# A change to a kernel

A Trainium2 kernel in raw Bass. Each change is traced through the code before it is run; then its result is given, and at the end why.

## The inputs

From the reference program:

~~~python
kernel_name = 'mk_flamingo_gated_d4_seqx_r8_5169d8'
~~~

The reference program's inputs, by name, type and shape:

~~~text
x: float32 [8, 128, 128]
ctx_1024: float32 [8, 128, 128]
g_xattn: float32 [4]
g_ffn: float32 [4]
L0_xattn_Wi_w: float32 [8, 384]
L0_xattn_Wi_b: float32 [8]
L0_xattn_Wf_w: float32 [8, 384]
L0_xattn_Wf_b: float32 [8]
L0_xattn_gn_w: float32 [128]
L0_xattn_gn_b: float32 [128]
L0_ffn_Wg: float32 [128, 8]
L0_ffn_W_in: float32 [8, 128, 512]
L0_ffn_W_out: float32 [8, 256, 128]
L1_xattn_W: float32 [128, 256]
L1_xattn_b: float32 [128]
L1_ffn_w_gate: float32 [384, 128]
L1_ffn_w_up: float32 [384, 128]
L1_ffn_w_down: float32 [128, 384]
L2_xattn_Wk1: float32 [16, 128, 8]
L2_xattn_Wv1: float32 [16, 128, 8]
L2_xattn_Wq1: float32 [16, 128, 8]
L2_xattn_Wo1: float32 [128, 128]
L2_xattn_bo1: float32 [128]
L2_xattn_Wk2: float32 [16, 128, 8]
L2_xattn_Wv2: float32 [16, 128, 8]
L2_xattn_Wq2: float32 [16, 128, 8]
L2_xattn_Wo2: float32 [128, 128]
L2_xattn_bo2: float32 [128]
L2_xattn_Wf: float32 [128, 128]
L2_xattn_bf: float32 [128]
L2_xattn_g1: float32 [128]
L2_xattn_b1: float32 [128]
L2_xattn_g2: float32 [128]
L2_xattn_b2: float32 [128]
L2_xattn_g3: float32 [128]
L2_xattn_b3: float32 [128]
L2_ffn_router_w: float32 [8, 128]
L2_ffn_w13: float32 [8, 128, 512]
L2_ffn_w2: float32 [8, 256, 128]
L3_xattn_Wq: float32 [128, 128]
L3_xattn_bq: float32 [128]
L3_xattn_Wk: float32 [128, 128]
L3_xattn_bk: float32 [128]
L3_xattn_Wv: float32 [128, 128]
L3_xattn_bv: float32 [128]
L3_xattn_Wo: float32 [128, 128]
L3_xattn_bo: float32 [128]
L3_ffn_gate_W: float32 [128, 8]
L3_ffn_W1: float32 [8, 128, 64]
L3_ffn_b1: float32 [8, 64]
L3_ffn_W2: float32 [8, 64, 128]
L3_ffn_b2: float32 [8, 128]
L3_ffn_Ws1: float32 [128, 64]
L3_ffn_bs1: float32 [64]
L3_ffn_Ws2: float32 [64, 128]
L3_ffn_bs2: float32 [128]
L3_ffn_route_scale: float32 []
~~~

## The kernel

This version passes the check below. Parts that the changes do not touch are left out, as marked.

~~~python
from contextlib import ExitStack
import concourse.bass as bass
from concourse import mybir
F32 = mybir.dt.float32
F16 = mybir.dt.float16
BF16 = mybir.dt.bfloat16
ALU = mybir.AluOpType
ACT = mybir.ActivationFunctionType
AX = mybir.AxisListType
NB = 8
P = 128
D = 128
NE = 8
F = 256
CAP = 320
I1 = 384
H0, D0 = 8, 16
HA, DA = 16, 8
SLOT0, SLOTA = 64, 32
PSUM_BANKS, BANK = 8, 512
MASKED = -1.0e30
MAGIC = 12582912.0
QMAX = 32767.0
QMAX4 = 7.0
FPS = 2
HALF = 4
NORMS = {"x0_norm": 1e-5, "x0_group": 1e-5, "x1_norm": 1e-5, "x1_out": 1e-5, "f1_down": 1e-5, "a_wo": 1e-6,
         "b_wo": 1e-6, "b_f": 1e-6, "b_last": 1e-5, "x3_norm": 1e-5, "c_wo": 1e-5}
NORM_OF = {"x0_z": "x0_norm", "f0_z": "x0_group", "x1_z": "x1_norm", "f1_z": "x1_out", "x2_z": "f1_down",
           "a_norm": "a_wo", "b_norm": "b_wo", "b_last": "b_f", "f2_z": "b_last", "x3_z": "x3_norm", "f3_z": "c_wo"}
Z_STAGES = ("x0_z", "f0_z", "x1_z", "f1_z", "x2_z", "f2_z", "x3_z", "f3_z")
T_STAGES = tuple(s[:2] + "_t" for s in Z_STAGES)
ATT = ["stack", "max", "again", "exp", "av", "back", "wt"]
CHAINS = {
    "n0": ["x0_norm", "x0_z", "x0_t", "x0_gate"],
    "fg": ["x0_forget"],
    "s0": ["split0"],
    "w1": ["w1"],
    "w8": ["w8"],
    "x0": ["x0_split", "x0_stack", "x0_score", "x0_cut", "x0_value", "x0_group", "f0_z", "f0_t"],
    "r0": ["f0_route"],
    "rt": ["router"],
    "s2": ["split2"],
    "f0": ["f0_up", "f0_cut", "f0_down"],
    "so": ["split_out"],
    "x1": ["x1_norm", "x1_z", "x1_t", "x1_out", "f1_z", "f1_t"],
    "q1": ["f1_scale"],
    "u1": ["f1_up"],
# ... lines 49 to 56 left out
BATCHES = [(b, b, b // HALF) for b in range(NB)]
EXPERTS = [((e, g), e, g) for g in range(FPS) for e in range(NE)]
HALVES = [(g, 0, g) for g in range(FPS)]
ITEMS = {
# ... lines 61 to 65 left out
START = {
    "x0_norm": -6.97, "x0_z": -3.11, "x0_t": -1.76, "x0_gate": -0.54,
    "x0_forget": 13.47,
    "split0": 18.08,
    "w1": 26.45,
    "w8": 22.32,
    "x0_split": 12.8, "x0_stack": 13.8, "x0_score": 14.8, "x0_cut": 15.8, "x0_value": 16.8, "x0_group": 17.8,
    "f0_z": 18.8, "f0_t": 20.98,
    "f0_route": 28.19,
    "router": 33.32,
    "split2": 28.54,
    "f0_up": 30.5, "f0_cut": 31.0, "f0_down": 33.1,
    "split_out": 54.81,
# ... lines 79 to 94 left out
PERIOD = {"n0": 1.0, "s0": 0.79, "w8": 1.1, "x0": 1.0, "s2": 1.07, "f0": 2.0,
          "so": 0.5, "x1": 0.49, "u1": 0.62, "x2": 1.26, "f2": 1.95, "x3": 1.44}
GAP = {"f0": 7.63, "x1": 11.6, "x2": 0.94, "r2": 6.75, "f2": 7.64, "x3": 2.18, "r3": 5.17}
def schedule():
    steps = []
    for phase, names in CHAINS.items():
        for s, name in enumerate(names):
            for item, turn, half in ITEMS.get(phase, [(0, 0, 0)]):
                place = START[name] + turn * PERIOD.get(phase, 0.0) + half * GAP.get(phase, 0.0)
                steps.append((place, -s, name, item))
    return [("setup", 0)] + [(name, item) for _, _, name, item in sorted(steps, key=lambda step: step[:2])]
UNITS = {
    "setup": ["ctx0", "ctx1", "gate_w"], "w1": ["u"], "w8": ["u"], "router": ["u"],
    "x0_forget": ["csum", "at", "m"], "x0_stack": ["qk", "am"], "x0_score": ["e0", "e1", "s0", "s1"],
    "x0_value": ["u"], "f0_route": ["logit", "cum", "total"], "x1_out": ["u"], "f1_scale": ["t", "b"],
    "f1_up": ["up", "gate"], "f1_gate": ["t", "b"], "f1_prod": ["t", "b"], "f1_out": ["t", "b"], "f1_down": ["u"],
    "b_qt": ["t"], "b_q": ["q"], "b_ft": ["t"], "b_f": ["f"], "f2_route": ["logit"],
    "f3_route": ["logit"], "f3_gt": ["gt"], "f3_up": [f"h{k}" for k in range(5)],
    "f3_gate": [f"gate{k}" for k in range(4)],
    "f3_down": ["o"],
}
# ... lines 116 to 121 left out
def psum_units(stage, item):
    if stage == "x0_gate":
        return ["gates"] if item == 0 else []
    return UNITS.get(stage, [])
class Banks:
    def __init__(self, order, psum, full, free):
        self.psum, self.full, self.free = psum, full, free
        self.place = {}
        n = 0
        for stage, item in order:
            for name in psum_units(stage, item):
                self.place[stage, item, name] = (n % PSUM_BANKS, n // PSUM_BANKS)
                n += 1
    def tile(self, *key):
        k, _ = self.place[key]
        return self.psum[:, k * BANK:(k + 1) * BANK]
    def take(self, pe, *key):
        k, turn = self.place[key]
        if turn:
            pe.wait_ge(self.free[k], turn)
        return self.psum[:, k * BANK:(k + 1) * BANK]
    def freed(self, *key):
        k, turn = self.place[key]
        return self.free[k], turn + 1
    def filled_at(self, *key):
        k, turn = self.place[key]
        return self.full[k], turn + 1
    def fill(self, ins, *key):
        ins.then_inc(self.full[self.place[key][0]], 1)
    def filled(self, eng, *key):
        k, turn = self.place[key]
        eng.wait_ge(self.full[k], turn + 1)
    def emptied(self, eng, *key):
        k, turn = self.place[key]
        eng.wait_ge(self.free[k], turn + 1)
    def get(self, eng, *key):
        self.filled(eng, *key)
        return self.tile(*key)
class Chain:
    def __init__(self, eng, own):
        self.eng, self.own, self.count, self.last = eng, own, {}, None
    def do(self, ins, sem=None):
        sem = self.own if sem is None else sem
        if isinstance(sem, tuple):
            ins.then_inc(sem[0], 1)
            self.last = sem
            return
        ins.then_inc(sem, 1)
        n = self.count[sem.name] = self.count.get(sem.name, 0) + 1
        self.last = (sem, n)
    def sync(self):
        self.eng.wait_ge(*self.last)
def bc(ap, shape):
    return ap.to_broadcast(list(shape))
def gated_stack(nc, t):
    order = schedule()
    with ExitStack() as ctx:
        def sb(name, shape, dt=F32):
            return ctx.enter_context(nc.sbuf_tensor(name, shape, dt))
        sems = {}
        def sem(name):
            if name not in sems:
                sems[name] = ctx.enter_context(nc.semaphore(name))
            return sems[name]
# ... lines 186 to 192 left out
        ident = sb("ident", [P, P])
# ... lines 194 to 202 left out
        tg = sb("tg", [P, 8])
# ... lines 204 to 209 left out
        work = sb("work", [P, 4096])
        win = stage_f32[:, :].rearrange("p (e f) -> p e f", e=NE)
        winh = {k: t_[:, 0:NE * F].bitcast(F16).rearrange("p (e f) -> p e f", e=NE) for k, t_ in split.items()}
        winl = {k: t_[:, NE * F:2 * NE * F].bitcast(F16).rearrange("p (e f) -> p e f", e=NE) for k, t_ in split.items()}
        def carve(region, *tiles):
            at_, out = 0, []
            for shape, dt in tiles:
                n = 1
                for k in shape:
                    n *= k
                words = n if dt == F32 else n // 2
                v_ = region[:, at_:at_ + words]
                if dt != F32:
                    v_ = v_.bitcast(dt)
                names = " ".join("abcd"[:len(shape)])
                if len(shape) > 1:
                    v_ = v_.rearrange(f"p ({names}) -> p {names}", **{"abcd"[i]: shape[i] for i in range(1, len(shape))})
                out.append(v_)
                at_ += words
            assert at_ <= region.shape[1]
            return out
# ... lines 231 to 262 left out
        vecs = ["L0_xattn_gn_w", "L0_xattn_gn_b", "L1_xattn_b", "L2_xattn_bo1", "L2_xattn_g1",
                "L2_xattn_b1", "L2_xattn_bo2", "L2_xattn_g2", "L2_xattn_b2", "L2_xattn_bf",
                "L2_xattn_g3", "L2_xattn_b3", "L3_xattn_bo", "L3_ffn_bs2"]
        rows = sb("rows", [P, len(vecs), D])
        bqkv = sb("bqkv", [P, 3, D])
        def vec(name):
            return rows[:, vecs.index(name), :]
        stats = sb("stats", [P, NB, 6])
# ... lines 271 to 277 left out
        cs = sb("cs", [P, NB, H0])
        aT = sb("aT", [NB * H0, P])
        mT = sb("mT", [NB * H0, P])
        mm = sb("mm", [P, NB, H0])
        floor = sb("floor", [P, NB, H0])
        nrm = sb("nrm", [P, H0])
        hm = sb("hm", [P, H0])
        sq = sb("sq", [P, D])
        hv = sb("hv", [P, NB, H0])
        hr = sb("hr", [P, NB, H0])
        lg = sb("lg", [P, NB, NE])
        pr = sb("pr", [P, NB, NE])
        p2 = sb("p2", [P, NB, NE])
        eq = sb("eq", [P, NB, NE])
        top = sb("top", [P, NB, 1])
        oh = sb("oh", [P, 2, NB, NE])
        cum = sb("cum", [P, 2, NB, NE])
# ... lines 295 to 308 left out
        q_last = sb("q_last", [P, 1])
        qs = sb("qs", [P, NB, HA, SLOTA], F16)
        ks = sb("ks", [P, NB, HA, SLOTA], F16)
        rden = sb("rden", [P, HA])
        t2 = c
        hh = t1
        acc = at
        mst, am, q0, k0, qk0, ch0, cl0 = carve(
            phase, ((NB * H0, SLOT0), F16), ((2, 8, P), F16), ((2, H0, SLOT0), F16),
            ((2, H0, SLOT0), F16), ((2, 8, P), F16), ((2, H0, P), F16), ((2, H0, P), F16))
        xq, up, gt = carve(phase, ((NB * P,), F32), ((3, NB * P), F32), ((3, NB * P), F32))
        pT, qkT = carve(phase, ((2, 4, 4, P), F32), ((NB, 8, P), F16))
        act, hidh, hidl = carve(work, ((2, 2, BANK), F32), ((2, 2, BANK), F16), ((2, 2, BANK), F16))
        v0, ast, w1 = carve(work, ((NB, H0, 2 * D0 + 1), F16), ((NB * H0, SLOT0), F16), ((2 * D,), F32))
        at_names = ("a_wt", "b_qt", "b_wt", "b_ft", "c_wt")
        sg, *at_tiles = carve(split["f0"], ((3, NB * P), F32), *[((P,), F32)] * len(at_names))
        h3s = [carve(split[f], ((5, BANK), F32))[0] for f in ("f0", "f2")]
        atT = dict(zip(at_names, at_tiles))
        avT, q32 = carve(wout[:, :, :, :].rearrange("p e c d -> p (e c d)"), ((2, 4, P), F32), ((2, 3, D), F32))
        q2T, vAw = carve(stage_f32, ((NB, 4, P), F16), ((NB, HA * (DA + 1) + SLOTA - DA - 1), F32))
        vA = vAw[:, :, 0:HA * (DA + 1)].rearrange("p b (h d) -> p b h d", h=HA)
        (dec,) = carve(split["f2"], ((4, 4, P), F32))
        dec = dec.rearrange("p (b j) h q -> p b j h q", b=2)
        gT = cmeanB[0:NE, :, :]
        q_of = {n: i for i, n in enumerate(q_cols)}
        def col(tile, name, n=1):
            return tile[:, q_of[name]:q_of[name] + n]
        psum = ctx.enter_context(nc.psum_tensor("psum", [P, PSUM_BANKS * BANK], F32))
        full = [sem(f"bank{k}_full") for k in range(PSUM_BANKS)]
        free = [sem(f"bank{k}_free") for k in range(PSUM_BANKS)]
        banks = Banks(order, psum, full, free)
        def turns(*stages):
            return {o: n for n, o in enumerate(o for o in order if o[0] in stages)}
# ... lines 342 to 350 left out
        assert list(pt_turn) == [(s[0], b) for s, b in pt_users]
        def groups(tile, n):
            return tile.rearrange("p (i g) q -> p g i q", g=n)
        def as16(tile):
            return tile.bitcast(F16)
        done = sem("stored")
# ... lines 357 to 396 left out
        for g, _, _ in loads:
            n_loads[g] = n_loads.get(g, 0) + 16
        def loaded(eng, *groups):
            for g in groups:
                eng.wait_ge(sem("loaded_" + g), n_loads[g])
        @block.sync
        def _(sp):
            with nc.allow_non_contiguous_dma(reason="weights laid out once"):
                for g, dst, src in loads:
                    if g == "win2" and dst is win:
                        sp.wait_ge(sem("win_split"), NE)
                    if g == "win2" and dst is not win:
                        sp.wait_ge(sem("wout_split"), NE)
                    sp.dma_start(dst, src).then_inc(sem("loaded_" + g), 16)
            for b in range(NB):
                sp.wait_ge(sem("x_final"), (b // HALF + 1) * HALF)
                sp.dma_start(t["out"][b], x[:, b, :]).then_inc(done, 16)
            sp.wait_ge(done, 16 * NB)
        @block.gpsimd
        def _(pool):
            ch = Chain(pool, sem("pool_step"))
            def rsqrt(col, eps, ready):
                pool.wait_ge(*ready)
                ch.do(pool.tensor_scalar(vr[:, col:col + 1], mv[:, col, 1:2], eps, None, ALU.add))
                ch.sync()
                ch.do(pool.tensor_tensor(rstd[:, col:col + 1], vr[:, col:col + 1], mhalf[:, 0:1], ALU.pow),
                      sem("rstd_ready"))
            for stage, b in order:
                if stage == "setup":
                    ch.do(pool.memset(ident[:, :], 0.0))
                    ch.do(pool.memset(mhalf[:, :], -0.5))
                    ch.sync()
                    ch.do(pool.affine_select(out=ident[:, :], in_=ident[:, :], compare_op=ALU.not_equal, fill=1.0,
                                             base=0, pattern=[[-1, P]], channel_multiplier=1), sem("ident_ready"))
                    ch.do(pool.memset(tri[:, :], 1.0))
                    ch.do(pool.memset(maskT[:, :, :], 0.0))
                    ch.do(pool.memset(maskQ[:, :, :], 0.0))
                    ch.sync()
                    ch.do(pool.affine_select(out=tri[:, :], in_=tri[:, :], compare_op=ALU.is_ge, fill=0.0,
                                             base=0, pattern=[[1, P]], channel_multiplier=-1))
                    ch.do(pool.affine_select(out=maskT[:, :, :], in_=maskT[:, :, :], compare_op=ALU.is_ge,
                                             fill=MASKED, base=0, pattern=[[0, 4], [1, P]], channel_multiplier=-1))
                    ch.do(pool.affine_select(out=maskQ[:, :, :], in_=maskQ[:, :, :], compare_op=ALU.is_ge,
                                             fill=MASKED, base=0, pattern=[[0, 4], [-1, P]], channel_multiplier=1),
# ... lines 441 to 456 left out
                elif stage == "x0_split":
                    if b == 0:
                        loaded(pool, "x")
                        pool.wait_ge(sem("stack_zeros"), 1)
                    cb = c[:, b, :].rearrange("p (h d) -> p h d", h=H0)
                    kk = k0[:, b % 2, :, :]
                    pool.wait_ge(sem("k0_high"), b + 1)
                    ch.do(pool.tensor_tensor(kk[:, :, D0:2 * D0], cb, kk[:, :, 0:D0], ALU.subtract), sem("k0_ready"))
                    ch.do(pool.tensor_tensor(v0[:, b, :, D0 + 1:2 * D0 + 1], cb, kk[:, :, 0:D0], ALU.subtract), sem("v0_ready"))
                elif stage == "x0_cut":
                    pool.wait_ge(sem("ch0_ready"), 2 * b + 1)
                    ch.do(pool.tensor_tensor(groups(cl0[:, b % 2, :, :], 2)[:, 0], dec[:, b % 2, 0, :, :], groups(ch0[:, b % 2, :, :], 2)[:, 0], ALU.subtract),
                          sem("cl0_ready_0"))
                elif stage in ("split0", "split2"):
                    f = "f0" if stage == "split0" else "f2"
                    pool.wait_ge(sem("win_high"), (NE if f == "f2" else 0) + b + 1)
                    ch.do(pool.tensor_tensor(winl[f][:, b, :], win[:, b, :], winh[f][:, b, :], ALU.subtract),
                          sem("win_split"))
                    if f == "f0":
# ... lines 476 to 495 left out
                elif stage == "f1_gate":
                    pool.wait_ge(sem("scale_gate"), 1)
                    for k in range(3):
                        ch.do(pool.tensor_scalar(up[:, k, :], up[:, k, :], col(q_inv, "up"), MAGIC, ALU.mult, ALU.add))
                        ch.sync()
                        ch.do(pool.tensor_scalar(up[:, k, :], up[:, k, :], -MAGIC, None, ALU.add), sem("up_whole"))
                elif stage == "x0_value":
                    pool.wait_ge(sem("hv_ready"), b + 1)
                    ch.do(pool.tensor_tensor(hr[:, b, :], hv[:, b, :], mhalf[:, :], ALU.pow), sem("hr_ready"))
                if stage in NORMS:
                    rsqrt(b, NORMS[stage], (sem("stats_ready"), norm_turn[stage, b]))
        @block.tensor
        def _(pe):
            mm_ = nc.tensor.matmul
            tr = nc.tensor.transpose
            def one(out, a, b_):
                return mm_(out, a, b_, start=True, stop=True)
            def to_T(key, b):
                pe.wait_ge(sem(key[:2] + "_z"), b + 1)
                u = banks.take(pe, key, b, "u")
                banks.fill(tr(u[:, 0:P], z[:, b, :], ident[:, :]), key, b, "u")
            for stage, b in order:
# ... lines 518 to 590 left out
                elif stage == "x0_score":
# ... lines 592 to 606 left out
                    for j in range(4):
                        for g in range(2):
                            r = 64 * g
                            last = one(us[g][:, j * P:(j + 1) * P], qk0[r:r + 48, b % 2, 4 + j, :], qk0[r:r + 48, b % 2, j, :])
                            if j == 3:
                                banks.fill(last, stage, b, f"s{g}")
                elif stage == "x0_value":
                    for j in range(2):
                        pe.wait_ge(sem(f"cl0_ready_{j}"), b + 1)
                    pe.wait_ge(sem("v0_ready"), b + 1)
                    u = banks.take(pe, stage, b, "u")
                    n = 2 * D0 + 1
                    for h in range(H0):
                        mm_(u[:, h * n:(h + 1) * n], ch0[:, b % 2, h, :], v0[:, b, h, :], start=True, stop=False)
                        last = mm_(u[:, h * n:h * n + D0 + 1], cl0[:, b % 2, h, :], v0[:, b, h, 0:D0 + 1], start=False, stop=True)
                    banks.fill(last, stage, b, "u")
                elif stage in ("f0_route", "f2_route", "f3_route"):
                    w = {"f0_route": wg0, "f2_route": routerT, "f3_route": wg3}[stage]
                    if stage == "f2_route" and b == 0:
                        banks.emptied(pe, "router", 0, "u")
                    if stage == "f3_route":
# ... lines 628 to 785 left out
                elif stage in ("a_av", "b_av", "c_av"):
# ... lines 787 to 789 left out
                    for j in range(4):
                        pe.wait_ge(*banks.freed(m + "_exp", b, f"t{j}"))
                        for i in range(4):
                            h = 4 * i + j
                            last = one(u[32 * i:32 * i + SLOTA, j * P:(j + 1) * P], vAw[:, b, h * (DA + 1):h * (DA + 1) + SLOTA], pT[:, n % 2, j, i, :])
                    banks.fill(last, stage, b, "av")
                elif stage in ("a_back", "b_back", "c_back"):
                    pe.wait_ge(*banks.freed(stage[0] + "_av", b, "av"))
                    u = banks.take(pe, stage, b, "back")
                    for j in range(4):
                        last = tr(u[:, j * P:(j + 1) * P], avT[:, pt_turn[stage[0], b] % 2, j, :], ident[:, :])
                    banks.fill(last, stage, b, "back")
                elif stage in ("a_wt", "b_wt", "c_wt"):
                    pe.wait_ge(*banks.freed(stage[0] + "_back", b, "back"))
                    u = banks.take(pe, stage, b, "t")
                    banks.fill(tr(u[:, 0:P], at[:, b, :], ident[:, :]), stage, b, "t")
# ... lines 806 to 844 left out
        def _(act_):
            ch = Chain(act_, sem("act_step"))
            A = nc.scalar.activation
            def copy_free(stage, b, name, out, view):
                u = banks.get(act_, stage, b, name)
                ch.do(A(out, view(u), ACT.Copy), banks.freed(stage, b, name))
            for stage, b in order:
                if stage == "setup":
                    loaded(act_, "x0")
                    ch.do(A(tg[:, :], tg[:, :], ACT.Tanh), sem("tg_ready"))
# ... lines 855 to 871 left out
                elif stage == "x0_split":
                    if b == 0:
                        act_.wait_ge(sem("stack_zeros"), 1)
                    cb = c[:, b, :].rearrange("p (h d) -> p h d", h=H0)
                    kk = k0[:, b % 2, :, :]
                    ch.do(A(kk[:, :, 0:D0], cb, ACT.Copy))
                    ch.do(A(v0[:, b, :, 0:D0], cb, ACT.Copy))
                    ch.do(A(kk[:, :, 2 * D0:3 * D0], cb, ACT.Copy), sem("k0_high"))
                elif stage in ("split0", "split2"):
                    f = "f0" if stage == "split0" else "f2"
                    if b == 0:
                        loaded(act_, *(("win", "wout") if f == "f0" else ("win2",)))
                        if f == "f2":
                            for j in range(2):
                                act_.wait_ge(sem(f"cl0_ready_{j}"), NB)
                    if f == "f0":
                        ch.do(A(wout16[:, 0, b, :, :], wout[:, b, :, :], ACT.Copy))
                    ch.do(A(winh[f][:, b, :], win[:, b, :], ACT.Copy), sem("win_high"))
                elif stage == "split_out":
                    if b == 0:
                        loaded(act_, "win2")
                        banks.filled(act_, "f0_down", list(down_turn)[NE * FPS - 1][1], "u")
                    ch.do(A(wout16[:, 0, b, :, :], wout[:, b, :, :], ACT.Copy), sem("wout_high"))
# ... lines 895 to 901 left out
                elif stage == "x0_forget":
# ... lines 903 to 907 left out
                    ch.do(A(floor[:, :, :], gb[:, :, :], ACT.Exp, scale=-1.0), sem("floor_ready"))
                elif stage == "x0_stack":
                    if b >= 2:
                        banks.filled(act_, "x0_score", b - 2, "s1")
                    copy_free(stage, b, "qk", qk0[:, b % 2, :, :], lambda u: as16(u).rearrange("p (s q) -> p s q", s=8))
                    copy_free(stage, b, "am", am[:, b % 2, :, :], lambda u: as16(u).rearrange("p (s q) -> p s q", s=8))
                elif stage == "x0_score":
                    for j in range(2):
                        if b >= 2:
                            act_.wait_ge(sem(f"cl0_ready_{j}"), b - 1)
                        u = banks.get(act_, stage, b, f"e{j}")
                        ch.do(A(dec[:, b % 2, j, :, :], u.rearrange("p (h q) -> p h q", h=4), ACT.Exp), banks.freed(stage, b, f"e{j}"))
                elif stage == "x0_cut":
                    if b >= 2:
                        banks.filled(act_, "x0_value", b - 2, "u")
                    for j in range(2):
                        banks.emptied(act_, "x0_score", b, f"s{j}")
                        ch.do(A(groups(ch0[:, b % 2, :, :], 2)[:, j], dec[:, b % 2, j, :, :], ACT.Copy), sem("ch0_ready"))
                elif stage in ("f0_route", "f2_route", "f3_route"):
                    bs = slice(0, NB) if stage == "f0_route" else slice(HALF * b, HALF * (b + 1))
                    banks.emptied(act_, stage, b, "logit")
                    ch.do(A(pr[:, bs, :], lg[:, bs, :], ACT.Exp, scale=-1.0 if stage == "f3_route" else 1.0), sem("route_exp"))
                elif stage == "f3_gt":
                    copy_free(stage, b, "gt", gT[:, 4 * b:4 * b + 4, :], lambda u: u[0:NE, :].rearrange("p (b q) -> p b q", b=4))
                elif stage in ("f0_up", "f2_up"):
                    e, g = b
# ... lines 934 to 994 left out
        def _(dve):
            ch = Chain(dve, sem("dve_step"))
            v = nc.vector
            tt, ts, stt = v.tensor_tensor, v.tensor_scalar, v.scalar_tensor_tensor
            def free_of(*key):
                return banks.freed(*key)
            def get(stage, b, name):
                return banks.get(dve, stage, b, name)
            def norm_stats(src, b):
                ch.do(v.bn_stats(stats[:, b, :], src))
                ch.sync()
                ch.do(v.bn_aggr(mv[:, b, :], stats[:, b, :]), sem("stats_ready"))
            def normalise(stage, out, src, b, signal):
                turn = norm_turn[NORM_OF[stage], b]
                dve.wait_ge(sem("rstd_ready"), turn)
                ch.do(ts(out, src, mv[:, b, 0:1], rstd[:, b:b + 1], ALU.subtract, ALU.mult), signal)
            def twice(out, src, n):
                ch.do(v.tensor_copy(out, bc(src.unsqueeze(2), [P, n, 2, src.shape[-1]])))
            def split_q(m, b, src, i, signal=None):
                st = (qs, ks)[i][:, b, :, :]
                src = src.rearrange("p (h d) -> p h d", h=HA)
                lo = 2 if i == 0 else 1
                hi2 = 1 if i == 0 else 2
                twice(st[:, :, 0:4 * DA].rearrange("p h (s d) -> p h s d", d=DA)[:, :, 0:hi2 + 1:hi2, :], src, HA)
                ch.sync()
                ch.do(tt(st[:, :, lo * DA:(lo + 1) * DA], src, st[:, :, 0:DA], ALU.subtract), signal)
            def split_v(b, src, signal):
                src = src.rearrange("p (h d) -> p h d", h=HA)
                ch.do(v.tensor_copy(vA[:, b, :, 0:DA], src), signal)
            def pick(i, probs, bs, nb):
                ch.sync()
                ch.do(v.tensor_reduce(top[:, bs, 0], probs, AX.X, ALU.max))
                ch.sync()
                ch.do(tt(eq[:, bs, :], probs, bc(top[:, bs, :], [P, nb, NE]), ALU.is_equal))
                ch.sync()
                ch.do(tt(eq[:, bs, :], eq[:, bs, :], rank[:, bs, :], ALU.mult))
                ch.sync()
                ch.do(v.tensor_reduce(top[:, bs, 0], eq[:, bs, :], AX.X, ALU.max))
                ch.sync()
                ch.do(tt(oh[:, i, bs, :], eq[:, bs, :], bc(top[:, bs, :], [P, nb, NE]), ALU.is_equal),
                      sem("oh_ready") if i and nb == NB else None)
            def top2(bs, nb):
                dve.wait_ge(sem("route_consts"), 1)
                pick(0, pr[:, bs, :], bs, nb)
                ch.sync()
                ch.do(ts(p2[:, bs, :], oh[:, 0, bs, :], -3.0e38, None, ALU.mult))
                ch.sync()
                ch.do(tt(p2[:, bs, :], p2[:, bs, :], pr[:, bs, :], ALU.add))
                pick(1, p2[:, bs, :], bs, nb)
            def global_max(stage, cols):
                u = get(stage, 0, "t")
                ch.do(v.tensor_reduce(m1[0:cols, 0:1], u[0:cols, 0:P], AX.X, ALU.max), free_of(stage, 0, "t"))
                ch.sync()
                if cols == 2:
                    ch.do(ts(m1b[0:2, 0:2], ident[0:2, 0:2], m1[0:2, 0:1], None, ALU.mult), sem("m1_ready"))
                else:
                    ch.do(v.tensor_copy(m1b[0:1, 0:1], m1[0:1, 0:1]), sem("m1_ready"))
                return get(stage, 0, "b")[:, 0:cols]
            def scale_of(name, u, n, stage, signal=None):
                s_, un, iv = (col(t_, name, n) for t_ in (q_scale, q_unit, q_inv))
                ch.do(tt(s_, u, un, ALU.mult), free_of(stage, 0, "b"))
                ch.sync()
                ch.do(ts(s_, s_, 1.0 / QMAX, 1e-12, ALU.mult, ALU.max))
                ch.sync()
                ch.do(v.reciprocal(iv, s_))
                ch.sync()
                ch.do(tt(iv, iv, un, ALU.mult), signal)
                ch.sync()
            for stage, b in order:
                if stage == "setup":
                    for st_ in (ast, mst):
                        ch.do(v.memset(st_.rearrange("p h s -> p (h s)").bitcast(F32), 0.0))
                    ch.do(v.memset(q0[:, :, :, 3 * D0:SLOT0], 0.0))
                    ch.do(v.memset(k0[:, :, :, 3 * D0:SLOT0], 0.0))
                    ch.do(v.memset(v0[:, :, :, D0:D0 + 1], 1.0), sem("stack_zeros"))
                    ch.sync()
                    ch.do(v.memset(ast[:, :, 3:6], 1.0))
                    ch.do(v.memset(mst[:, :, 0:3], 1.0))
                    ch.do(v.memset(magic[:, :], MAGIC))
                    ch.do(v.memset(ones[:, :], 1.0), sem("ones_ready"))
                elif stage == "x0_split":
                    if b == 0:
                        ch.do(v.memset(qs[:, :, :, 3 * DA:4 * DA], 0.0))
# ... lines 1078 to 1118 left out
                elif stage == "x0_forget":
# ... lines 1120 to 1125 left out
                    ch.do(stt(ga[:, :, :], gf[:, :, :], -1.0, gf[:, :, :], ALU.mult, ALU.max), sem("abs_f"))
                    dve.wait_ge(sem("softplus"), 1)
                    ch.do(stt(gf[:, :, :], gf[:, :, :], 0.0, gb[:, :, :], ALU.min, ALU.subtract), sem("log_forget"))
                    u = get(stage, 0, "csum")[:, 0:NB * H0].rearrange("p (b h) -> p b h", b=NB)
# ... lines 1130 to 1148 left out
                elif stage == "x0_score":
                    for j in range(2):
                        banks.emptied(dve, stage, b, f"e{j}")
                        u = get(stage, b, f"s{j}").rearrange("p (h q) -> p h q", h=4)
                        ch.do(stt(dec[:, b % 2, j, :, :], u, D0 ** -0.5, dec[:, b % 2, j, :, :], ALU.mult, ALU.mult),
                              free_of(stage, b, f"s{j}"))
                elif stage == "x0_cut":
                    dve.wait_ge(sem("ch0_ready"), 2 * b + 2)
                    ch.do(tt(groups(cl0[:, b % 2, :, :], 2)[:, 1], dec[:, b % 2, 1, :, :], groups(ch0[:, b % 2, :, :], 2)[:, 1], ALU.subtract),
                          sem("cl0_ready_1"))
                elif stage == "x0_value":
                    u = get(stage, b, "u")[:, 0:H0 * (2 * D0 + 1)].rearrange("p (h d) -> p h d", h=H0)
                    if b == 0:
                        dve.wait_ge(sem("floor_ready"), 1)
                        ch.do(ts(floor[:, :, :], floor[:, :, :], 1e-6, None, ALU.add))
                        ch.sync()
                    ch.do(v.tensor_reduce(nrm[:, :], u[:, :, D0:D0 + 1], AX.X, ALU.max, apply_absolute_value=True))
                    ch.sync()
                    ch.do(stt(nrm[:, :], nrm[:, :], 1e-6, floor[:, b, :], ALU.add, ALU.max))
                    ch.sync()
                    ch.do(v.reciprocal(nrm[:, :], nrm[:, :]))
                    ch.sync()
                    h3d = hh[:, b, :].rearrange("p (h d) -> p h d", h=H0)
                    ch.do(v.tensor_copy(h3d, u[:, :, D0 + 1:2 * D0 + 1]))
                    ch.sync()
                    ch.do(tt(h3d, u[:, :, 0:D0], h3d, ALU.add), free_of(stage, b, "u"))
                    ch.sync()
                    ch.do(tt(h3d, h3d, bc(nrm[:, :].unsqueeze(2), [P, H0, D0]), ALU.mult))
                    ch.sync()
                    ch.do(v.tensor_reduce(hm[:, :], h3d, AX.X, ALU.add))
                    ch.sync()
                    ch.do(stt(h3d, bc(hm[:, :].unsqueeze(2), [P, H0, D0]), -1.0 / D0, h3d, ALU.mult, ALU.add))
                    ch.sync()
                    ch.do(tt(sq[:, :], hh[:, b, :], hh[:, b, :], ALU.mult))
                    ch.sync()
                    ch.do(v.tensor_reduce(hv[:, b, :], sq[:, :].rearrange("p (h d) -> p h d", h=H0), AX.X, ALU.add))
                    ch.sync()
                    ch.do(ts(hv[:, b, :], hv[:, b, :], 1.0 / D0, 1e-5, ALU.mult, ALU.add), sem("hv_ready"))
                elif stage == "x0_group":
                    if b == 0:
                        loaded(dve, "rows")
                        dve.wait_ge(sem("tg_ready"), 1)
                    dve.wait_ge(sem("hr_ready"), b + 1)
                    h3d = hh[:, b, :].rearrange("p (h d) -> p h d", h=H0)
                    ch.do(tt(h3d, h3d, bc(hr[:, b, :].unsqueeze(2), [P, H0, D0]), ALU.mult))
                    ch.sync()
                    ch.do(tt(hh[:, b, :], hh[:, b, :], vec("L0_xattn_gn_w"), ALU.mult))
                    ch.sync()
                    ch.do(tt(hh[:, b, :], hh[:, b, :], vec("L0_xattn_gn_b"), ALU.add))
                    ch.sync()
                    ch.do(stt(x[:, b, :], hh[:, b, :], tg[:, 0:1], x[:, b, :], ALU.mult, ALU.add))
                    ch.sync()
                    norm_stats(x[:, b, :], b)
                elif stage in ("f0_route", "f2_route", "f3_route"):
                    n = {"f0_route": 1, "f2_route": 2, "f3_route": 3}[stage]
                    nb = NB if n == 1 else HALF
                    bs = slice(nb * b, nb * (b + 1))
# ... lines 1206 to 1210 left out
                    else:
                        ch.do(v.tensor_copy(lg[:, bs, :], u), free_of(stage, b, "logit"))
                    dve.wait_ge(sem("route_exp"), route_turn[stage, b] + 1)
                    if n < 3:
                        ch.do(v.tensor_reduce(gsum[:, bs, 0], pr[:, bs, :], AX.X, ALU.add))
# ... lines 1216 to 1227 left out
                    if n == 1:
# ... lines 1229 to 1233 left out
                            ch.do(v.tensor_copy(cum[:, k, :, :], u[:, k, :, :]), free_of(stage, 0, "cum") if k else None)
                        ch.sync()
                        dve.wait_ge(*free_of(stage, 0, "total"))
                        ch.do(v.tensor_tensor_scan(inc[:, :, :].rearrange("p e b -> p (e b)"), reset[:, :, :].rearrange("p e b -> p (e b)"),
                                                   tot[:, :, :].rearrange("p e b -> p (e b)"), 0.0, ALU.mult, ALU.add))
# ... lines 1239 to 1317 left out
                elif stage == "f1_gate":
# ... lines 1319 to 1323 left out
                    for k in range(4):
                        if k < 3:
                            dve.wait_ge(sem("gate_rounded"), k + 1)
                            ch.do(ts(gt[:, k, :], gt[:, k, :], -MAGIC, None, ALU.add), sem("gate_whole"))
                        if k > 0:
                            i = k - 1
                            dve.wait_ge(sem("sig_rounded"), k)
                            ch.do(ts(sg[:, i, :], sg[:, i, :], MAGIC + 65535.0, -MAGIC, ALU.min, ALU.add))
                            ch.sync()
                            dve.wait_ge(sem("gate_whole"), k)
                            ch.do(tt(gt[:, i, :], gt[:, i, :], sg[:, i, :], ALU.mult))
                            ch.sync()
                            ch.do(v.tensor_reduce(part[:, 0, i:i + 1], gt[:, i, :], AX.X, ALU.max, apply_absolute_value=True))
                elif stage == "f1_prod":
# ... lines 1338 to 1342 left out
                    for k in range(3):
                        dve.wait_ge(sem("up_whole"), k + 1)
                        dve.wait_ge(sem("prod_rounded"), k + 1)
                        ch.do(stt(sg[:, k, :], gt[:, k, :], -MAGIC, up[:, k, :], ALU.add, ALU.mult))
                        ch.sync()
                        ch.do(v.tensor_reduce(part[:, 0, k:k + 1], sg[:, k, :], AX.X, ALU.max, apply_absolute_value=True))
                elif stage == "f1_out":
# ... lines 1350 to 1354 left out
                    for g in range(4):
                        dve.wait_ge(sem("out_rounded"), g + 1)
                        o = sg[:, :, g * 2 * P:(g + 1) * 2 * P]
                        ch.do(ts(o, o, -MAGIC, None, ALU.add), sem("o_ready"))
# ... lines 1359 to 1364 left out
                elif stage in ("a_kv", "b_kv", "c_kv"):
                    m = stage[0]
                    if m == "a" and b == 0:
                        dve.wait_ge(sem("vA_ones"), 1)
                    u = get(stage, b, "qkv")
                    f = free_of(stage, b, "qkv")
# ... lines 1371 to 1455 left out
_INS = ["x", "ctx_1024", "g_xattn", "g_ffn", "L0_xattn_Wi_w", "L0_xattn_Wi_b", "L0_xattn_Wf_w", "L0_xattn_Wf_b",
# ... lines 1457 to 1464 left out
def kernel(**inputs):
# ... lines 1466 to 1471 left out
    for name in _INS:
# ... lines 1473 to 1476 left out
        tensors[name] = nc.dram_tensor(f"in_{name}", a.shape, _mybir.dt.from_np(a.dtype), kind="ExternalInput").ap()
    tensors["out"] = nc.dram_tensor("out", (8, 128, 128), _mybir.dt.float32, kind="ExternalOutput").ap()
# ... lines 1479 to 1482 left out
~~~

## The check

Each version is built for the chip and then run in the instruction-level simulator with its race detector on. The run must end, and the outputs must be finite and agree with the reference within bounds. A version can fail by a data race, a semaphore race, a deadlock, NaN or inf, wrong values, a read of memory that it has not written, or a refusal by the build. The simulator fills memory that was never written with NaN and refuses most reads of bytes that still belong to an earlier tile.

## Change 1, to the kernel above

~~~diff
--- before.py
+++ after.py
@@ -37,7 +37,7 @@
     "s0": ["split0"],
     "w1": ["w1"],
     "w8": ["w8"],
-    "x0": ["x0_split", "x0_stack", "x0_score", "x0_cut", "x0_value", "x0_group", "f0_z", "f0_t"],
+    "x0": ["x0_split", "x0_stack", "x0_score", "x0_value", "x0_back", "x0_group", "f0_z", "f0_t"],
     "r0": ["f0_route"],
     "rt": ["router"],
     "s2": ["split2"],
@@ -69,7 +69,7 @@
     "split0": 18.08,
     "w1": 26.45,
     "w8": 22.32,
-    "x0_split": 12.8, "x0_stack": 13.8, "x0_score": 14.8, "x0_cut": 15.8, "x0_value": 16.8, "x0_group": 17.8,
+    "x0_split": 12.8, "x0_stack": 13.8, "x0_score": 14.8, "x0_value": 15.8, "x0_back": 16.8, "x0_group": 17.8,
     "f0_z": 18.8, "f0_t": 20.98,
     "f0_route": 28.19,
     "router": 33.32,
@@ -106,7 +106,7 @@
 UNITS = {
     "setup": ["ctx0", "ctx1", "gate_w"], "w1": ["u"], "w8": ["u"], "router": ["u"],
     "x0_forget": ["csum", "at", "m"], "x0_stack": ["qk", "am"], "x0_score": ["e0", "e1", "s0", "s1"],
-    "x0_value": ["u"], "f0_route": ["logit", "cum", "total"], "x1_out": ["u"], "f1_scale": ["t", "b"],
+    "x0_value": ["u"], "x0_back": ["u"], "f0_route": ["logit", "cum", "total"], "x1_out": ["u"], "f1_scale": ["t", "b"],
     "f1_up": ["up", "gate"], "f1_gate": ["t", "b"], "f1_prod": ["t", "b"], "f1_out": ["t", "b"], "f1_down": ["u"],
     "b_qt": ["t"], "b_q": ["q"], "b_ft": ["t"], "b_f": ["f"], "f2_route": ["logit"],
     "f3_route": ["logit"], "f3_gt": ["gt"], "f3_up": [f"h{k}" for k in range(5)],
@@ -281,8 +281,7 @@
         mm = sb("mm", [P, NB, H0])
         floor = sb("floor", [P, NB, H0])
         nrm = sb("nrm", [P, H0])
-        hm = sb("hm", [P, H0])
-        sq = sb("sq", [P, D])
+        cm = sb("cm", [P, NB * H0])
         hv = sb("hv", [P, NB, H0])
         hr = sb("hr", [P, NB, H0])
         lg = sb("lg", [P, NB, NE])
@@ -313,13 +312,14 @@
         t2 = c
         hh = t1
         acc = at
-        mst, am, q0, k0, qk0, ch0, cl0 = carve(
+        mst, am, q0, k0, qk0, avT0, sq = carve(
             phase, ((NB * H0, SLOT0), F16), ((2, 8, P), F16), ((2, H0, SLOT0), F16),
-            ((2, H0, SLOT0), F16), ((2, 8, P), F16), ((2, H0, P), F16), ((2, H0, P), F16))
+            ((2, H0, SLOT0), F16), ((2, 8, P), F16), ((2, 2, P), F32), ((2, D), F32))
         xq, up, gt = carve(phase, ((NB * P,), F32), ((3, NB * P), F32), ((3, NB * P), F32))
         pT, qkT = carve(phase, ((2, 4, 4, P), F32), ((NB, 8, P), F16))
         act, hidh, hidl = carve(work, ((2, 2, BANK), F32), ((2, 2, BANK), F16), ((2, 2, BANK), F16))
-        v0, ast, w1 = carve(work, ((NB, H0, 2 * D0 + 1), F16), ((NB * H0, SLOT0), F16), ((2 * D,), F32))
+        n0 = D0 + 1
+        v0, ast, w1 = carve(work, ((NB, H0 * n0 + SLOTA - n0), F32), ((NB * H0, SLOT0), F16), ((2 * D,), F32))
         at_names = ("a_wt", "b_qt", "b_wt", "b_ft", "c_wt")
         sg, *at_tiles = carve(split["f0"], ((3, NB * P), F32), *[((P,), F32)] * len(at_names))
         h3s = [carve(split[f], ((5, BANK), F32))[0] for f in ("f0", "f2")]
@@ -431,6 +431,8 @@
                     ch.do(pool.memset(tri[:, :], 1.0))
                     ch.do(pool.memset(maskT[:, :, :], 0.0))
                     ch.do(pool.memset(maskQ[:, :, :], 0.0))
+                    ch.do(pool.memset(v0[:, :, 0:H0 * n0].rearrange("p b (h d) -> p b h d", h=H0)[:, :, :, D0:n0], 1.0))
+                    ch.do(pool.memset(v0[:, :, H0 * n0:H0 * n0 + SLOTA - n0], 0.0))
                     ch.sync()
                     ch.do(pool.affine_select(out=tri[:, :], in_=tri[:, :], compare_op=ALU.is_ge, fill=0.0,
                                              base=0, pattern=[[1, P]], channel_multiplier=-1))
@@ -462,11 +464,18 @@
                     kk = k0[:, b % 2, :, :]
                     pool.wait_ge(sem("k0_high"), b + 1)
                     ch.do(pool.tensor_tensor(kk[:, :, D0:2 * D0], cb, kk[:, :, 0:D0], ALU.subtract), sem("k0_ready"))
-                    ch.do(pool.tensor_tensor(v0[:, b, :, D0 + 1:2 * D0 + 1], cb, kk[:, :, 0:D0], ALU.subtract), sem("v0_ready"))
-                elif stage == "x0_cut":
-                    pool.wait_ge(sem("ch0_ready"), 2 * b + 1)
-                    ch.do(pool.tensor_tensor(groups(cl0[:, b % 2, :, :], 2)[:, 0], dec[:, b % 2, 0, :, :], groups(ch0[:, b % 2, :, :], 2)[:, 0], ALU.subtract),
-                          sem("cl0_ready_0"))
+                    if b == 0:
+                        pool.wait_ge(sem("cm_ready"), 1)
+                    ch.do(pool.tensor_tensor(v0[:, b, 0:H0 * n0].rearrange("p (h d) -> p h d", h=H0)[:, :, 0:D0], cb,
+                                             bc(cm[:, b * H0:(b + 1) * H0].unsqueeze(2), [P, H0, D0]), ALU.subtract), sem("v0_ready"))
+                    if b == 0:
+                        loaded(pool, "rows")
+                        pool.wait_ge(sem("tg_ready"), 1)
+                        i = vecs.index("L0_xattn_gn_w")
+                        ch.do(pool.tensor_scalar(rows[:, i:i + 2, :], rows[:, i:i + 2, :], tg[:, 0:1], None, ALU.mult))
+                        ch.sync()
+                    pool.wait_ge(sem("x0_z"), b + 1)
+                    ch.do(pool.tensor_tensor(x[:, b, :], x[:, b, :], vec("L0_xattn_gn_b"), ALU.add), sem("x_biased"))
                 elif stage in ("split0", "split2"):
                     f = "f0" if stage == "split0" else "f2"
                     pool.wait_ge(sem("win_high"), (NE if f == "f2" else 0) + b + 1)
@@ -499,7 +508,7 @@
                         ch.do(pool.tensor_scalar(up[:, k, :], up[:, k, :], col(q_inv, "up"), MAGIC, ALU.mult, ALU.add))
                         ch.sync()
                         ch.do(pool.tensor_scalar(up[:, k, :], up[:, k, :], -MAGIC, None, ALU.add), sem("up_whole"))
-                elif stage == "x0_value":
+                elif stage == "x0_back":
                     pool.wait_ge(sem("hv_ready"), b + 1)
                     ch.do(pool.tensor_tensor(hr[:, b, :], hv[:, b, :], mhalf[:, :], ALU.pow), sem("hr_ready"))
                 if stage in NORMS:
@@ -611,14 +620,19 @@
                             if j == 3:
                                 banks.fill(last, stage, b, f"s{g}")
                 elif stage == "x0_value":
-                    for j in range(2):
-                        pe.wait_ge(sem(f"cl0_ready_{j}"), b + 1)
                     pe.wait_ge(sem("v0_ready"), b + 1)
                     u = banks.take(pe, stage, b, "u")
-                    n = 2 * D0 + 1
-                    for h in range(H0):
-                        mm_(u[:, h * n:(h + 1) * n], ch0[:, b % 2, h, :], v0[:, b, h, :], start=True, stop=False)
-                        last = mm_(u[:, h * n:h * n + D0 + 1], cl0[:, b % 2, h, :], v0[:, b, h, 0:D0 + 1], start=False, stop=True)
+                    for g in range(2):
+                        banks.emptied(pe, "x0_score", b, f"s{g}")
+                        for j in range(4):
+                            h = 2 * j + g
+                            last = one(u[32 * j:32 * j + SLOTA, g * P:(g + 1) * P], v0[:, b, h * n0:h * n0 + SLOTA], dec[:, b % 2, g, j, :])
+                    banks.fill(last, stage, b, "u")
+                elif stage == "x0_back":
+                    banks.emptied(pe, "x0_value", b, "u")
+                    u = banks.take(pe, stage, b, "u")
+                    for g in range(2):
+                        last = tr(u[:, g * P:(g + 1) * P], avT0[:, b % 2, g, :], ident[:, :])
                     banks.fill(last, stage, b, "u")
                 elif stage in ("f0_route", "f2_route", "f3_route"):
                     w = {"f0_route": wg0, "f2_route": routerT, "f3_route": wg3}[stage]
@@ -875,15 +889,13 @@
                     cb = c[:, b, :].rearrange("p (h d) -> p h d", h=H0)
                     kk = k0[:, b % 2, :, :]
                     ch.do(A(kk[:, :, 0:D0], cb, ACT.Copy))
-                    ch.do(A(v0[:, b, :, 0:D0], cb, ACT.Copy))
                     ch.do(A(kk[:, :, 2 * D0:3 * D0], cb, ACT.Copy), sem("k0_high"))
                 elif stage in ("split0", "split2"):
                     f = "f0" if stage == "split0" else "f2"
                     if b == 0:
                         loaded(act_, *(("win", "wout") if f == "f0" else ("win2",)))
                         if f == "f2":
-                            for j in range(2):
-                                act_.wait_ge(sem(f"cl0_ready_{j}"), NB)
+                            banks.filled(act_, "x0_value", NB - 1, "u")
                     if f == "f0":
                         ch.do(A(wout16[:, 0, b, :, :], wout[:, b, :, :], ACT.Copy))
                     ch.do(A(winh[f][:, b, :], win[:, b, :], ACT.Copy), sem("win_high"))
@@ -912,17 +924,20 @@
                     copy_free(stage, b, "qk", qk0[:, b % 2, :, :], lambda u: as16(u).rearrange("p (s q) -> p s q", s=8))
                     copy_free(stage, b, "am", am[:, b % 2, :, :], lambda u: as16(u).rearrange("p (s q) -> p s q", s=8))
                 elif stage == "x0_score":
-                    for j in range(2):
-                        if b >= 2:
-                            act_.wait_ge(sem(f"cl0_ready_{j}"), b - 1)
-                        u = banks.get(act_, stage, b, f"e{j}")
-                        ch.do(A(dec[:, b % 2, j, :, :], u.rearrange("p (h q) -> p h q", h=4), ACT.Exp), banks.freed(stage, b, f"e{j}"))
-                elif stage == "x0_cut":
                     if b >= 2:
                         banks.filled(act_, "x0_value", b - 2, "u")
                     for j in range(2):
-                        banks.emptied(act_, "x0_score", b, f"s{j}")
-                        ch.do(A(groups(ch0[:, b % 2, :, :], 2)[:, j], dec[:, b % 2, j, :, :], ACT.Copy), sem("ch0_ready"))
+                        u = banks.get(act_, stage, b, f"e{j}")
+                        ch.do(A(dec[:, b % 2, j, :, :], u.rearrange("p (h q) -> p h q", h=4), ACT.Exp), banks.freed(stage, b, f"e{j}"))
+                elif stage == "x0_value":
+                    if b >= 2:
+                        banks.filled(act_, "x0_back", b - 2, "u")
+                    copy_free(stage, b, "u", avT0[:, b % 2, :, :], lambda u: u[:, 0:2 * P].rearrange("p (g q) -> p g q", g=2))
+                elif stage == "x0_back":
+                    if b >= 2:
+                        act_.wait_ge(sem("hv_ready"), b - 1)
+                    u = banks.get(act_, stage, b, "u")[:, 0:2 * P].rearrange("p (g j r) -> p g j r", g=2, j=4)
+                    ch.do(A(sq[:, b % 2, :].rearrange("p (g j d) -> p g j d", g=2, j=4), u[:, :, :, 0:D0], ACT.Square), sem("sq_ready"))
                 elif stage in ("f0_route", "f2_route", "f3_route"):
                     bs = slice(0, NB) if stage == "f0_route" else slice(HALF * b, HALF * (b + 1))
                     banks.emptied(act_, stage, b, "logit")
@@ -1065,8 +1080,7 @@
                     for st_ in (ast, mst):
                         ch.do(v.memset(st_.rearrange("p h s -> p (h s)").bitcast(F32), 0.0))
                     ch.do(v.memset(q0[:, :, :, 3 * D0:SLOT0], 0.0))
-                    ch.do(v.memset(k0[:, :, :, 3 * D0:SLOT0], 0.0))
-                    ch.do(v.memset(v0[:, :, :, D0:D0 + 1], 1.0), sem("stack_zeros"))
+                    ch.do(v.memset(k0[:, :, :, 3 * D0:SLOT0], 0.0), sem("stack_zeros"))
                     ch.sync()
                     ch.do(v.memset(ast[:, :, 3:6], 1.0))
                     ch.do(v.memset(mst[:, :, 0:3], 1.0))
@@ -1152,51 +1166,39 @@
                         u = get(stage, b, f"s{j}").rearrange("p (h q) -> p h q", h=4)
                         ch.do(stt(dec[:, b % 2, j, :, :], u, D0 ** -0.5, dec[:, b % 2, j, :, :], ALU.mult, ALU.mult),
                               free_of(stage, b, f"s{j}"))
-                elif stage == "x0_cut":
-                    dve.wait_ge(sem("ch0_ready"), 2 * b + 2)
-                    ch.do(tt(groups(cl0[:, b % 2, :, :], 2)[:, 1], dec[:, b % 2, 1, :, :], groups(ch0[:, b % 2, :, :], 2)[:, 1], ALU.subtract),
-                          sem("cl0_ready_1"))
-                elif stage == "x0_value":
-                    u = get(stage, b, "u")[:, 0:H0 * (2 * D0 + 1)].rearrange("p (h d) -> p h d", h=H0)
+                elif stage == "x0_gate":
+                    if b == NB - 1:
+                        ch.do(v.tensor_reduce(cm[:, :], c[:, :, :].rearrange("p b (h d) -> p (b h) d", d=D0), AX.X, ALU.add))
+                        ch.sync()
+                        ch.do(ts(cm[:, :], cm[:, :], 1.0 / D0, None, ALU.mult), sem("cm_ready"))
+                elif stage == "x0_back":
+                    u = get(stage, b, "u")[:, 0:2 * P].rearrange("p (g j r) -> p g j r", g=2, j=4)
+                    n2 = nrm[:, :].rearrange("p (g j) -> p g j", g=2)
                     if b == 0:
                         dve.wait_ge(sem("floor_ready"), 1)
                         ch.do(ts(floor[:, :, :], floor[:, :, :], 1e-6, None, ALU.add))
                         ch.sync()
-                    ch.do(v.tensor_reduce(nrm[:, :], u[:, :, D0:D0 + 1], AX.X, ALU.max, apply_absolute_value=True))
-                    ch.sync()
-                    ch.do(stt(nrm[:, :], nrm[:, :], 1e-6, floor[:, b, :], ALU.add, ALU.max))
-                    ch.sync()
-                    ch.do(v.reciprocal(nrm[:, :], nrm[:, :]))
-                    ch.sync()
-                    h3d = hh[:, b, :].rearrange("p (h d) -> p h d", h=H0)
-                    ch.do(v.tensor_copy(h3d, u[:, :, D0 + 1:2 * D0 + 1]))
-                    ch.sync()
-                    ch.do(tt(h3d, u[:, :, 0:D0], h3d, ALU.add), free_of(stage, b, "u"))
-                    ch.sync()
-                    ch.do(tt(h3d, h3d, bc(nrm[:, :].unsqueeze(2), [P, H0, D0]), ALU.mult))
-                    ch.sync()
-                    ch.do(v.tensor_reduce(hm[:, :], h3d, AX.X, ALU.add))
-                    ch.sync()
-                    ch.do(stt(h3d, bc(hm[:, :].unsqueeze(2), [P, H0, D0]), -1.0 / D0, h3d, ALU.mult, ALU.add))
-                    ch.sync()
-                    ch.do(tt(sq[:, :], hh[:, b, :], hh[:, b, :], ALU.mult))
-                    ch.sync()
-                    ch.do(v.tensor_reduce(hv[:, b, :], sq[:, :].rearrange("p (h d) -> p h d", h=H0), AX.X, ALU.add))
-                    ch.sync()
-                    ch.do(ts(hv[:, b, :], hv[:, b, :], 1.0 / D0, 1e-5, ALU.mult, ALU.add), sem("hv_ready"))
+                    ch.do(v.tensor_reduce(n2, u[:, :, :, D0:n0], AX.X, ALU.max, apply_absolute_value=True))
+                    ch.sync()
+                    ch.do(stt(n2, n2, 1e-6, floor[:, b, :].rearrange("p (j g) -> p g j", g=2), ALU.add, ALU.max))
+                    ch.sync()
+                    ch.do(stt(nrm[:, :], nrm[:, :], 1e-5, nrm[:, :], ALU.mult, ALU.mult))
+                    dve.wait_ge(sem("sq_ready"), b + 1)
+                    ch.do(v.tensor_reduce(hv[:, b, :], sq[:, b % 2, :].rearrange("p (h d) -> p h d", h=H0), AX.X, ALU.add))
+                    ch.sync()
+                    ch.do(stt(hv[:, b, :], hv[:, b, :], 1.0 / D0, nrm[:, :], ALU.mult, ALU.add), sem("hv_ready"))
                 elif stage == "x0_group":
                     if b == 0:
-                        loaded(dve, "rows")
                         dve.wait_ge(sem("tg_ready"), 1)
+                    u = banks.tile("x0_back", b, "u")[:, 0:2 * P].rearrange("p (g j r) -> p g j r", g=2, j=4)
                     dve.wait_ge(sem("hr_ready"), b + 1)
-                    h3d = hh[:, b, :].rearrange("p (h d) -> p h d", h=H0)
-                    ch.do(tt(h3d, h3d, bc(hr[:, b, :].unsqueeze(2), [P, H0, D0]), ALU.mult))
+                    ch.do(tt(hh[:, b, :].rearrange("p (j g d) -> p g j d", g=2, d=D0), u[:, :, :, 0:D0],
+                             bc(hr[:, b, :].rearrange("p (g j) -> p g j", g=2).unsqueeze(3), [P, 2, 4, D0]), ALU.mult), free_of("x0_back", b, "u"))
                     ch.sync()
                     ch.do(tt(hh[:, b, :], hh[:, b, :], vec("L0_xattn_gn_w"), ALU.mult))
                     ch.sync()
-                    ch.do(tt(hh[:, b, :], hh[:, b, :], vec("L0_xattn_gn_b"), ALU.add))
-                    ch.sync()
-                    ch.do(stt(x[:, b, :], hh[:, b, :], tg[:, 0:1], x[:, b, :], ALU.mult, ALU.add))
+                    dve.wait_ge(sem("x_biased"), b + 1)
+                    ch.do(tt(x[:, b, :], hh[:, b, :], x[:, b, :], ALU.add))
                     ch.sync()
                     norm_stats(x[:, b, :], b)
                 elif stage in ("f0_route", "f2_route", "f3_route"):
~~~

### Trace

1. Hunks in order.
 - CHAINS and START: x0_cut goes; x0_value moves to 15.8; x0_back is new at 16.8.
 - UNITS: x0_back takes one PSUM unit "u".
 - SBUF: hm and sq [P,D] go; cm [P,64] comes. The phase carve swaps ch0 and cl0 for avT0 (2,2,P) F32 and sq (2,D) F32. v0 becomes (NB, 8*17+15=151) F32 in work.
 - Pool: setup memsets of v0; x0_split computes v0 = c - cm, scales rows, adds the bias to x; hr moves to x0_back.
 - PE: the value matmul is transposed, fp32, column tiled; x0_back transposes twice.
 - ACT: no v0 copy; split2 waits on x0_value full; new waits on dec; avT0 copy; Square.
 - DVE: cm in x0_gate; new x0_back and x0_group.

2. Space. Old phase words for ch0 and cl0: 2*8*128/2 = 1024 each, 2048 in all. New: 512 + 256 = 768. Phase shrinks. Work: v0 was 8*8*33/2 = 1056 words and is 8*151 = 1208; ast is 64*64... the shape (64, 64) F16 is 2048 words; w1 is 256. The sum 1208 + 2048 + 256 = 3512 is at most 4096. Fits.

3. Mathematics. The old form: h = (S v)/n, mean removed over 16, variance, rsqrt(var + 1e-5). Removing cm per source row and head makes S(v - mean) mean-free, so that holds. With raw o, h = o/n, and h*rsqrt(mean(h²)+1e-5) = o*rsqrt(mean(o²)+1e-5*n²). The code forms nrm = (nrm*1e-5)*nrm and hv = sum/16 + nrm. It is exact in algebra. n = max(|den|+1e-6, floor+1e-6) matches the old order.

4. Value matmul. lhsT = v0[:, b, h*17 : h*17+32], K=128, M=32; rhs = dec[:, b%2, g, j, :], N=128. Output partitions 32j..32j+31, columns g*128. Is h = 2j+g right? Old ch0 had 8 heads, groups(.,2) maps "(i g)" to g, i, so dec[g][i] is head 2i+g. It agrees. For h=7 the slice is 119..151, exactly the row width. For h=0 columns 17..31 hold head 1's values, finite; for h=7 columns 136..150 are zeros from the memset. All v0 columns of block b are written by the setup memsets and the x0_split write. Output column 16 is the sum row (ones at D0). Four column tiles cover all 128 partitions, so avT0 reads written PSUM. Each matmul has start=True: its zero region is its own quadrant, and the second g clears the bits but keeps data, which is harmless without accumulation.

5. x0_back transpose of avT0[:, b%2, g, :] gives out[q, 32j+r] at g*128. The view "(g j r)" with g=2, j=4 gives r=32. D0:n0 is the denominator. tensor_reduce over X of [P,2,4,1] into n2 [P,2,4] is consistent. floor[:, b, "(j g)"] maps head 2j+g. nrm is stored in (g j) order; sq is written (g j d), hv reduces to (g j), hr keeps it. x0_group writes hh "(j g d)" viewed as g j d, with hr in (g j). Orders match.

6. Does PE wait for avT0's copy? The copy by ACT increments free of (x0_value, u); PE's emptied waits that. The value stage waits emptied x0_score s0, s1: the DVE product increments those. Reuse of dec: ACT Exp b waits x0_value b-2 full, which the last matmul sets; matmuls complete in program order by the Trainium skill's TensorE page. DVE writes dec after e{j} emptied. avT0 reuse waits x0_back b-2 full. sq reuse waits hv_ready b-1, which follows the reduce of b-2: count b-1 is item b-2. Sound.

7. PSUM reads by two engines. In x0_back ACT reads u for Square while DVE reads the same u for tensor_reduce. ACT waits full and DVE waits full; is there an order between them? DVE's code: get(stage, b, "u"), then `ch.do(v.tensor_reduce(n2, u[:, :, :, D0:n0]...` and only later `dve.wait_ge(sem("sq_ready"), b + 1)`. ACT waits only hv_ready b-1 and full. Nothing separates the two reads. The Trainium skill's PSUM page says two engines reading one bank × quadrant at once raises PSUM_COLLISION, ScalarE-read with VectorE-read included, even at disjoint columns. Both are released by the same increment of full[k], so the overlap is not an accident of timing. For b=0 DVE may be held by floor_ready and a floor op; for a middle item, b=4, both wait on the same bank fill. No later line orders them.

8. Does the old code hold each bank to one reader at a time? x0_score e{j} is read by ACT, s{j} by DVE, separate banks; f0_route orders ACT after the logit bank is freed. The new pair departs from that. Whether an intermediate wait in ACT makes Square later than DVE's reduce: Square's item b precedes in ACT order by schedule only; no semaphore of the reduce is waited on (hv_ready b-1 is an earlier item's).

9. x0_group reads the bank after hr_ready, which follows hv_ready, which follows sq_ready. ACT's read is complete by then. Its free increment covers Square. No fault there.

10. Semaphores and waits elsewhere. cm_ready: DVE emits it in x0_gate of item 7, START -0.54+7 = 6.46, before x0_split 12.8. cm needs all of c; c's writer lies in omitted lines. A possible reader before the write on DVE depends on that writer; some of the earlier branches are not printed. A second `elif stage == "x0_gate"` could be shadowed too; the lines left out do not show one.

11. Bias on x: Pool waits x0_z ≥ b+1, so normalisation has read x. rows scaled by tg at b=0: gn_w and gn_b are adjacent at indices 0 and 1. DVE reads gn_w in x0_group after hr_ready, which Pool issues after `ch.sync()` on the scale op. x_biased is awaited. v0 setup memset versus w1 and ast: separate ranges; the ones and the values are different columns. PE reads ones after v0_ready; Pool's `ch.sync()` covers the memsets only if the last completion implies earlier ones, and the queue is FIFO with later waited Pool work between.

12. split2 rewrites split["f2"], where dec lies; x0_value 7 full covers PE's reads and, through them, DVE's writes. No reader of dec remains.

13. Ranking. The one firm fault is step 7: Square on ACT and tensor_reduce on DVE read one bank of all four quadrants from the same fill, with no order between them. It is expected to be reported as a PSUM bank conflict, before values are compared. A lesser uncertainty is c's writer in unseen lines.

Verdict before the run: it fails with a data race (chance of passing: 17 in 100).

### Result

The version failed with a data race.

~~~text
PsumBankConflict: PSUM bank conflict (core 0): DVE READ(psum) and the earlier Activation READ(psum) both use PSUM bank 6, partitions 0-31, and nothing orders them: the earlier instruction is Activation instruction #37 and engine DVE is only synchronized with Activation instructions through #32.
Prior Instruction I-5855 : ACT Activation wait:S[bank6_full]>=4 out=[dt.float32@phase_set+5632:[[8192, 128], [1, 128]]] in=[dt.float32@psum_set+3072:[[4096, 128], [32, 8], [1, 16]], 0, 1, 0] func=ActivationFunctionType.Square  update:S[sq_ready]++1
Current Instruction I-7163 : DVE TensorReduce wait:S[dve_step]>=33 out=[dt.float32@nrm_set:[[8, 128], [1, 8]]] in=[dt.float32@psum_set+3088:[[4096, 128], [32, 8], [1, 1]]] op=AluOpType.max axis=AxisListType.X apply_absolute_value=True  update:S[dve_step]++1
~~~

## Trying a fix

Step 7 found this fault. Bank 6 starts at word 3072; Activation's `Square` reads from there, and DVE's reduce starts D0 = 16 words later, at 3088. Its `dve_step` wait shows item 0. The existing `sq_ready` wait must precede that reduce.

~~~diff
--- before.py
+++ after.py
@@ -1179,4 +1179,5 @@
                         ch.do(ts(floor[:, :, :], floor[:, :, :], 1e-6, None, ALU.add))
                         ch.sync()
+                    dve.wait_ge(sem("sq_ready"), b + 1)
                     ch.do(v.tensor_reduce(n2, u[:, :, :, D0:n0], AX.X, ALU.max, apply_absolute_value=True))
                     ch.sync()
@@ -1184,5 +1185,4 @@
                     ch.sync()
                     ch.do(stt(nrm[:, :], nrm[:, :], 1e-5, nrm[:, :], ALU.mult, ALU.mult))
-                    dve.wait_ge(sem("sq_ready"), b + 1)
                     ch.do(v.tensor_reduce(hv[:, b, :], sq[:, b % 2, :].rearrange("p (h d) -> p h d", h=H0), AX.X, ALU.add))
                     ch.sync()
~~~

Every DVE read of the `x0_back` bank now follows that item's `Square`, and `x0_group` follows through `hr_ready`. No new cycle arises: `Square` needs only the bank fill and, from item 2, `hv_ready` of an item two earlier. Space and counts stay as they were. The remaining risk is a later fault that the stop at item 0 hid, such as an order in left-out lines or a value outside the bounds. Chance of passing: 83 in 100.

The patched version passed the check.

The pass confirms that the missing order between the two reads was the fault, and shows no second one behind it; the patched version was not run on a chip. The patch cures it by moving an existing wait. It gives up the overlap of DVE's denominator steps with the Square; the `floor` addition of item 0 still precedes the wait. Signalling the denominator reduce and making ACT's Square wait for it would also serve.

## Why change 1 failed

The Trainium skill's PSUM page gives the rule: two different engines may not access one bank × quadrant at once, reads against reads included. By that page a chip raises PSUM_COLLISION when they overlap, and the readers mostly get wrong data. Before the change DVE alone evacuated the value product in `x0_value`, so no second engine read it.

The trace in hindsight. Step 7 decided it: it set both reads beside the one fill and noticed that the `sq_ready` wait came after the reduce. Its middle-item example was b=4, while the run stopped at item 0; the missing order is the same for both. The space totals of step 2 hold: 1208 + 2048 + 256 = 3512 words in `work`.

Step 10 rested on left-out lines for the writer of `c`. The patched version keeps those lines and passed, which settles that doubt for the simulator only.

Step 11 is false where it lets `ch.sync()` cover the `v0` memsets only if the last completion implies the earlier ones. That sync waits for `pool_step` to reach 7, and each of the seven memsets issued by then, the two of `v0` among them, adds one, so the count itself covers them all. Step 4 misnames the place of the sum: in the value product it is partition 32j + 16, and it becomes column 16 of a head's slice only after the transpose.

To carry over. When a change lets a second engine access a PSUM bank and 32-partition quadrant that another engine accesses, check that a completion wait separates the two engines' accesses, whichever goes first; a shared wait on the fill orders neither reader against the other.
